# A change to a kernel

A Trainium2 kernel in Tile. Each change is traced through the code before it is run; then its result is given, and at the end why.

## The inputs

From the reference program:

~~~python
kernel_name = 'mk_conv_attn_hybrid_d2_conv_nhwc256_ae8ea6'
~~~

The reference program's inputs, by name, type and shape:

~~~text
x: float32 [4, 32, 96, 256]
L0_conv_t_in_w: float32 [1024, 256]
L0_conv_t_conv_w: float32 [512, 4]
L0_conv_t_conv_b: float32 [512]
L0_conv_t_xproj_w: float32 [48, 512]
L0_conv_t_dt_w: float32 [512, 16]
L0_conv_t_dt_b: float32 [512]
L0_conv_t_A_log: float32 [512, 16]
L0_conv_t_D: float32 [512]
L0_conv_t_out_w: float32 [256, 512]
L0_conv_d_in_w: float32 [1024, 256]
L0_conv_d_conv_w: float32 [512, 4]
L0_conv_d_conv_b: float32 [512]
L0_conv_d_xproj_w: float32 [48, 512]
L0_conv_d_dt_w: float32 [512, 16]
L0_conv_d_dt_b: float32 [512]
L0_conv_d_A_log: float32 [512, 16]
L0_conv_d_D: float32 [512]
L0_conv_d_out_w: float32 [256, 512]
L1_attn_Wt: float32 [256, 32]
L1_attn_Wx: float32 [256, 32]
L1_attn_bh: float32 [32]
L1_attn_Wa: float32 [32, 1]
L1_attn_ba: float32 [1]
L1_ffn_W_gat: float32 [256, 16]
L1_ffn_att_src: float32 [4, 4]
L1_ffn_att_dst: float32 [4, 4]
L1_ffn_b_gat: float32 [16]
L1_ffn_ln_gamma: float32 [16]
L1_ffn_ln_beta: float32 [16]
L1_ffn_W1: float32 [4, 256, 512]
L1_ffn_b1: float32 [4, 512]
L1_ffn_W2: float32 [4, 512, 256]
L1_ffn_b2: float32 [4, 256]
L1_ffn_edge_index: int32 [2, 1048576]
~~~

## The kernel

This version passes the check below. Parts that the changes do not touch are left out, as marked.

~~~python
from contextlib import ExitStack
import concourse.bass as bass
import concourse.tile as tile
from concourse import bass_isa, mybir
from concourse._compat import with_exitstack
F32 = mybir.dt.float32
I32 = mybir.dt.int32
AF = mybir.ActivationFunctionType
ALU = mybir.AluOpType
AX = mybir.AxisListType
PSUM = bass.MemoryType.PSUM
P = 128
B, NV, S, C = 4, 32, 96, 256
TOK = NV * S
M = B * TOK
NT = TOK // P
KC = C // P
DI, DS, DR, DCONV = 512, 16, 16, 4
EC = DI // P
GN_G = 32
T = 384
SG = 4
U_ATT = 32
R_ATT = P // U_ATT
JB = 512
NJ = TOK // JB
HEADS, NEXP, FF = 4, 4, 512
HF = HEADS * NEXP
NE = 1048576
ECH = 4
EW = NE // P // ECH
EU, EG = 64, 2
NH = M // P
SRC_BITS = 14
VALID = 1 << (2 * SRC_BITS)
ROW = HEADS + HF
def mamba_weights(nc, pool, w, name):
    t = {}
    def load(key, shape, ap):
        t[key] = pool.tile(shape, F32, tag=f"{name}_{key}", name=f"{name}_{key}")
        nc.sync.dma_start(t[key], ap)
    load("in", [P, KC, 2 * DI], w["in_wT"].rearrange("(k p) e -> p k e", p=P))
    load("conv", [P, EC, DCONV], w["conv_w"].rearrange("(c p) k -> p c k", p=P))
    load("convb", [P, EC], w["conv_b"])
    load("xproj", [P, EC, DR + 2 * DS], w["xproj_wT"].rearrange("(c p) f -> p c f", p=P))
    load("dt", [DR, DI], w["dt_wT"])
    load("dtb", [P, EC], w["dt_b"])
    load("A", [P, EC, DS], w["A_log"].rearrange("(c p) s -> p c s", p=P))
    load("D", [P, EC], w["D"])
    load("out", [P, EC, C], w["out_wT"].rearrange("(c p) d -> p c d", p=P))
    nc.scalar.activation(t["A"], t["A"], AF.Exp)
    nc.vector.tensor_scalar(t["A"], t["A"], -1.0, None, ALU.mult)
    return t
def mamba_block(nc, pools, w, ident, xin, L):
    wk, st, ps, ps_y = pools
    nseq = T // L
    xc = wk.tile([P, EC, T], F32, tag="xc", name="xc", bufs=2)
    zs = wk.tile([P, EC, T], F32, tag="zs", name="zs", bufs=2)
    for e in range(2 * EC):
        px = ps.tile([P, T], F32, tag="pp", name="px")
        for k in range(KC):
            nc.tensor.matmul(px, w["in"][:, k, e * P:(e + 1) * P], xin[:, k, :],
                             start=(k == 0), stop=(k == KC - 1))
        if e >= EC:
            nc.scalar.activation(zs[:, e - EC, :], px, AF.Silu)
            continue
        acc = xc[:, e, :]
        nc.scalar.activation(acc, px, AF.Identity, bias=w["convb"][:, e:e + 1],
                             scale=w["conv"][:, e, DCONV - 1:DCONV])
        a3 = acc.rearrange("p (q l) -> p q l", l=L)
        p3 = px.rearrange("p (q l) -> p q l", l=L)
        for j in range(1, DCONV):
            nc.vector.scalar_tensor_tensor(
                a3[:, :, j:], p3[:, :, :L - j], w["conv"][:, e, DCONV - 1 - j:DCONV - j],
                a3[:, :, j:], ALU.mult, ALU.add)
        nc.scalar.activation(acc, acc, AF.Silu)
    pd = ps.tile([P, T], F32, tag="pp", name="pd")
    NF = DR + 2 * DS
    for e in range(EC):
        nc.tensor.matmul(pd[:NF, :], w["xproj"][:, e, :], xc[:, e, :],
                         start=(e == 0), stop=(e == EC - 1))
    dbl = wk.tile([NF, T], F32, tag="dbl", name="dbl", bufs=2)
    nc.vector.tensor_copy(dbl, pd[:NF, :])
    dt = wk.tile([P, EC, T], F32, tag="dt", name="dt", bufs=2)
    for e in range(EC):
        pt = ps.tile([P, T], F32, tag="pp", name="pt")
        nc.tensor.matmul(pt, w["dt"][:, e * P:(e + 1) * P], dbl[:DR, :], start=True, stop=True)
        nc.vector.tensor_scalar(dt[:, e, :], pt, w["dtb"][:, e:e + 1], None, ALU.add)
    ua = st.tile([P, EC, T], F32, tag="dB", name="ua")
    ub = st.tile([P, EC, T], F32, tag="h", name="ub")
    nc.scalar.activation(ua, dt, AF.Abs)
    nc.scalar.activation(ua, ua, AF.Exp, scale=-1.0)
    nc.vector.tensor_scalar(ub, ua, 1.0, None, ALU.add)
    nc.vector.scalar_tensor_tensor(ua, ub, 1.0, ua, ALU.subtract, ALU.subtract)
    nc.scalar.activation(ub, ub, AF.Ln)
    nc.vector.tensor_tensor(ub, ub, ua, ALU.subtract)
    nc.vector.scalar_tensor_tensor(dt, dt, 0.0, ub, ALU.max, ALU.add)
    dtu = wk.tile([P, EC, T], F32, tag="dtu", name="dtu", bufs=1)
    nc.vector.tensor_tensor(dtu, dt, xc, ALU.mult)
    py = [ps_y.tile([P, T], F32, tag=f"py{e}", name=f"py{e}") for e in range(EC)]
    for g in range(DS // SG):
        bc = []
        for o, name in ((DR, "bB"), (DR + DS, "bC")):
            t = st.tile([P, SG, T], F32, tag=name, name=name)
            for s in range(SG):
                r = o + g * SG + s
                pb = ps.tile([P, T], F32, tag="pb", name="pb")
                nc.tensor.matmul(pb, ident[:NF, r:r + 1].to_broadcast([NF, P]), dbl,
                                 start=True, stop=True)
                nc.scalar.copy(t[:, s, :], pb)
            bc.append(t)
        for e in range(EC):
            dA = st.tile([P, SG, T], F32, tag="dA", name="dA")
            for s in range(SG):
                nc.scalar.activation(dA[:, s, :], dt[:, e, :], AF.Exp,
                                     scale=w["A"][:, e, g * SG + s:g * SG + s + 1])
            nc.gpsimd.memset(dA.rearrange("p s (q l) -> p (s q) l", l=L)[:, :, 0:1], 0.0)
            dB = st.tile([P, SG, T], F32, tag="dB", name="dB")
            mul = nc.gpsimd if e == EC - 1 else nc.vector
            mul.tensor_tensor(dB, bc[0], dtu[:, e, :].unsqueeze(1).to_broadcast([P, SG, T]),
                              ALU.mult)
            h = st.tile([P, SG, T], F32, tag="h", name="h")
            nc.vector.tensor_tensor_scan(
                h.rearrange("p s t -> p (s t)"), dA.rearrange("p s t -> p (s t)"),
                dB.rearrange("p s t -> p (s t)"), 0.0, ALU.mult, ALU.add)
            nc.vector.tensor_tensor(h, h, bc[1], ALU.mult)
            for s in range(SG):
                nc.tensor.matmul(py[e], ident, h[:, s, :], start=(g == 0 and s == 0),
                                 stop=(g == DS // SG - 1 and s == SG - 1))
    yv = wk.tile([P, EC, T], F32, tag="yv", name="yv", bufs=1)
    for e in range(EC):
        nc.vector.scalar_tensor_tensor(yv[:, e, :], xc[:, e, :], w["D"][:, e:e + 1], py[e],
                                       ALU.mult, ALU.add)
    nc.vector.tensor_tensor(yv, yv, zs, ALU.mult)
    return yv
def layer0(tc, ident, a, x1):
    nc = tc.nc
    with ExitStack() as ctx:
        const = ctx.enter_context(tc.tile_pool(name="l0c", bufs=1))
        xp = ctx.enter_context(tc.tile_pool(name="l0x", bufs=1))
        wk = ctx.enter_context(tc.tile_pool(name="l0w", bufs=1))
        st = ctx.enter_context(tc.tile_pool(name="l0s", bufs=2))
        ps = ctx.enter_context(tc.tile_pool(name="l0p", bufs=2, space=PSUM))
        ps_y = ctx.enter_context(tc.tile_pool(name="l0y", bufs=1, space=PSUM))
        pools = (wk, st, ps, ps_y)
        gavg = const.tile([P, P], F32, tag="gavg", name="gavg")
        nc.sync.dma_start(gavg, a["gavg"])
        eps = const.tile([P, 1], F32, tag="eps", name="eps")
        nc.vector.memset(eps, 1e-5)
        wt = mamba_weights(nc, const, a["t"], "t")
        wd = mamba_weights(nc, const, a["d"], "d")
        for b in range(B):
            xn = xp.tile([P, KC, TOK], F32, tag="xn", name="xn")
            NB = TOK // 512
            stats = wk.tile([P, KC, NB, 6], F32, tag="gst", name="gst")
            mv = wk.tile([P, KC, 2], F32, tag="gmv", name="gmv")
            for k in range(KC):
                nc.sync.dma_start(xn[:, k, :], a["xT"][k * P:(k + 1) * P, b, :])
                for i in range(NB):
                    nc.vector.bn_stats(stats[:, k, i, :], xn[:, k, i * 512:(i + 1) * 512])
                nc.vector.bn_aggr(mv[:, k, :], stats[:, k].rearrange("p n s -> p (n s)"))
            gm = wk.tile([P, KC], F32, tag="gm", name="gm")
            gv = wk.tile([P, KC], F32, tag="gv", name="gv")
            pg = ps.tile([P, T], F32, tag="pp", name="pg")
            nc.tensor.matmul(pg[:, :KC], gavg, mv[:, :, 0], start=True, stop=True)
            nc.vector.tensor_copy(gm, pg[:, :KC])
            nc.vector.tensor_tensor(gv, mv[:, :, 0], gm, ALU.subtract)
            nc.vector.tensor_tensor(gv, gv, gv, ALU.mult)
            nc.vector.tensor_tensor(gv, gv, mv[:, :, 1], ALU.add)
            pg2 = ps.tile([P, T], F32, tag="pp", name="pg2")
            nc.tensor.matmul(pg2[:, :KC], gavg, gv, start=True, stop=True)
            rs = wk.tile([P, KC], F32, tag="rs", name="rs")
            nc.scalar.activation(rs, pg2[:, :KC], AF.Sqrt, bias=eps)
            nc.vector.reciprocal(rs, rs)
            for k in range(KC):
                nc.vector.tensor_scalar(xn[:, k, :], xn[:, k, :], gm[:, k:k + 1], rs[:, k:k + 1],
                                        ALU.subtract, ALU.mult)
            xt = xp.tile([P, KC, S, NV], F32, tag="xt", name="xt")
            nv = T // S
            for i in range(TOK // T):
                yv = mamba_block(nc, pools, wt, ident, xn[:, :, i * T:(i + 1) * T], S)
                for k in range(KC):
                    po = ps.tile([P, T], F32, tag="pp", name="po")
                    for e in range(EC):
                        nc.tensor.matmul(po, wt["out"][:, e, k * P:(k + 1) * P], yv[:, e, :],
                                         start=(e == 0), stop=(e == EC - 1))
                    nc.scalar.copy(xt[:, k, :, i * nv:(i + 1) * nv].rearrange("p s v -> p v s"),
                                   po.rearrange("p (v s) -> p v s", s=S))
            ns = T // NV
            nq = P // NV
            xtf = xt.rearrange("p k s v -> p k (s v)")
            for i in range(TOK // T):
                xr = wk.tile([P, T // P, C], F32, tag="xr", name="xr", bufs=2)
                for q in range(T // P):
                    s0 = i * ns + q * nq
                    nc.sync.dma_start(xr[:, q, :],
                                      a["x"][b, :, s0:s0 + nq, :].rearrange("v s c -> s v c"))
                yv = mamba_block(nc, pools, wd, ident, xtf[:, :, i * T:(i + 1) * T], NV)
                for q in range(T // P):
                    s0 = i * ns + q * nq
                    po = ps.tile([P, T], F32, tag="pp", name="po2")
                    for e in range(EC):
                        nc.tensor.matmul(po[:, :C], yv[:, e, q * P:(q + 1) * P], wd["out"][:, e, :],
                                         start=(e == 0), stop=(e == EC - 1))
                    nc.vector.tensor_tensor(xr[:, q, :], xr[:, q, :], po[:, :C], ALU.add)
                    nc.sync.dma_start(x1[b, :, s0:s0 + nq, :].rearrange("v s c -> s v c"),
                                      xr[:, q, :])
def layer_norm_rows(nc, small, src, dst, eps):
    n = src.shape[1]
    stats = small.tile([P, n, 6], F32, tag="lst", name="lst")
    mv = small.tile([P, n, 2], F32, tag="lmv", name="lmv")
    rs = small.tile([P, n], F32, tag="lrs", name="lrs")
    for i in range(n):
        nc.vector.bn_stats(stats[:, i, :], src[:, i, :])
        nc.vector.bn_aggr(mv[:, i, :], stats[:, i, :])
    nc.scalar.activation(rs, mv[:, :, 1], AF.Sqrt, bias=eps)
    nc.vector.reciprocal(rs, rs)
    for i in range(n):
        nc.vector.tensor_scalar(dst[:, i, :], src[:, i, :], mv[:, i, 0:1], rs[:, i:i + 1],
                                ALU.subtract, ALU.mult)
def attention(tc, ident, a, x1, x2, xn2T, hall, adst):
    nc = tc.nc
    GQ = P // R_ATT
    with ExitStack() as ctx:
        const = ctx.enter_context(tc.tile_pool(name="atc", bufs=1))
        rows = ctx.enter_context(tc.tile_pool(name="atr", bufs=1))
        big = ctx.enter_context(tc.tile_pool(name="atb", bufs=9))
        one = ctx.enter_context(tc.tile_pool(name="ato", bufs=1))
        small = ctx.enter_context(tc.tile_pool(name="ats", bufs=2))
        ps_e = ctx.enter_context(tc.tile_pool(name="ate", bufs=1, space=PSUM))
        ps_t = ctx.enter_context(tc.tile_pool(name="att", bufs=1, space=PSUM))
        ps_v = ctx.enter_context(tc.tile_pool(name="atv", bufs=1, space=PSUM))
        def load(name, shape, ap):
            t = const.tile(shape, F32, tag=name, name=name)
            nc.sync.dma_start(t, ap)
            return t
        wt = load("wt_rep", [P, KC, P], a["wt_rep"].rearrange("(k p) m -> p k m", p=P))
        wx = load("wx_rep", [P, KC, P], a["wx_rep"].rearrange("(k p) m -> p k m", p=P))
        bh = load("bh_rep", [P, 1], a["bh_rep"])
        wa = load("wa_blk", [P, P // (4 * R_ATT), 32], a["wa_blk"])
        ba = load("ba_rep", [P, 1], a["ba_rep"])
        wg = load("wg", [P, KC, HF], a["W_gat"].rearrange("(k p) f -> p k f", p=P))
        asr = load("as_rep", [P, HF], a["as_rep"])
        adr = load("ad_rep", [P, HF], a["ad_rep"])
        eps = const.tile([P, 1], F32, tag="eps1", name="eps1")
        nc.vector.memset(eps, 1e-5)
        def transposed(rows_n):
            out = []
            for k in range(KC):
                t = big.tile([P, TOK], F32, tag="th", name=f"xT{k}")
                for q in range(NT // 4):
                    pt = ps_t.tile([P, JB], F32, tag="pt", name="pt")
                    for i in range(4):
                        nc.tensor.transpose(pt[:, i * P:(i + 1) * P],
                                            rows_n[:, q * 4 + i, k * P:(k + 1) * P], ident)
                    nc.any.tensor_copy(t[:, q * JB:(q + 1) * JB], pt)
                out.append(t)
            return out
        for b in range(B):
            xr = rows.tile([P, NT, C], F32, tag="xr", name="xr")
            src = x1[b].rearrange("v s c -> (v s) c").rearrange("(n p) c -> p n c", p=P)
            for q in range(4):
                n0, n1 = q * NT // 4, (q + 1) * NT // 4
                nc.sync.dma_start(xr[:, n0:n1, :], src[:, n0:n1, :])
            xn = rows.tile([P, NT, C], F32, tag="xnr", name="xnr")
            layer_norm_rows(nc, small, xr, xn, eps)
            xT = transposed(xn)
            krep = one.tile([P, TOK], F32, tag="krep", name="krep")
            qsel = one.tile([P, TOK // R_ATT], F32, tag="qsel", name="qsel")
            for j in range(NJ):
                cols = slice(j * JB, (j + 1) * JB)
                pq = ps_v.tile([P, JB], F32, tag="pv", name="pq")
                for k in range(KC):
                    nc.tensor.matmul(pq, wt[:, k, :], xT[k][:, cols], start=(k == 0),
                                     stop=(k == KC - 1))
                for r in range(R_ATT):
# ... lines 277 to 280 left out
                pk = ps_v.tile([P, JB], F32, tag="pv", name="pk")
                for k in range(KC):
                    nc.tensor.matmul(pk, wx[:, k, :], xT[k][:, cols], start=(k == 0),
                                     stop=(k == KC - 1))
                nc.vector.tensor_scalar(krep[:, cols], pk, bh, None, ALU.add)
            def scores(t, pe, k):
                th = []
                for cg in range(4):
                    tl = big.tile([P, TOK], F32, tag="th", name="th")
                    nc.scalar.activation(
                        tl, krep, AF.Tanh,
                        bias=qsel[:, t * GQ + cg * 8 + k:t * GQ + cg * 8 + k + 1])
                    th.append(tl)
                for j in range(NJ):
                    for cg in range(4):
                        nc.tensor.matmul(pe[cg * 32:(cg + 1) * 32, j, :], wa[:, k, :],
                                         th[cg][:, j * JB:(j + 1) * JB],
                                         start=(k == 0), stop=(k == 7))
            def softmax(pe):
                mx = small.tile([P, 1], F32, tag="mx", name="mx")
                nb = small.tile([P, 1], F32, tag="nb", name="nb")
                sm = small.tile([P, 1], F32, tag="sm", name="sm")
                nc.vector.tensor_reduce(mx, pe, AX.XY, ALU.max)
                nc.vector.tensor_tensor(mx, mx, ba, ALU.add)
                nc.vector.tensor_tensor(nb, ba, mx, ALU.subtract)
                pr = big.tile([P, TOK], F32, tag="th", name="pr")
                nc.scalar.activation(pr.rearrange("p (j x) -> p j x", x=JB), pe, AF.Exp, bias=nb,
                                     accum_out=sm)
                nc.vector.reciprocal(sm, sm)
                return pr, sm
            def weigh(pr, pT, q):
                pt = ps_t.tile([P, JB], F32, tag="pt", name="ptw")
                for i in range(4):
                    n = q * 4 + i
                    nc.tensor.transpose(pt[:, i * P:(i + 1) * P], pr[:, n * P:(n + 1) * P], ident)
                nc.vector.tensor_copy(pT[:, q * JB:(q + 1) * JB], pt)
            def values(t, pT, sm):
                pv = ps_v.tile([P, JB], F32, tag="pv", name="pv")
                for n in range(NT):
                    nc.tensor.matmul(pv[:, :C], pT[:, n * P:(n + 1) * P], xn[:, n, :],
                                     start=(n == 0), stop=(n == NT - 1))
                nc.vector.scalar_tensor_tensor(xr[:, t, :], pv[:, :C], sm, xr[:, t, :],
                                               ALU.mult, ALU.add)
            before = None
            for t in range(NT + 1):
                if t < NT:
                    pe = ps_e.tile([P, NJ, JB], F32, tag="pe", name="pe")
                for k in range(8):
                    if t < NT:
                        scores(t, pe, k)
                    if before is not None:
                        if k == 0:
                            pT = one.tile([P, TOK], F32, tag="pT", name="pT")
# ... lines 334 to 344 left out
            ph = ps_v.tile([P, JB], F32, tag="pv", name="ph")
# ... lines 346 to 351 left out
            tmp = one.tile([P, NT, HF], F32, tag="gtmp", name="gtmp")
# ... lines 353 to 358 left out
def pack_edges(tc, edges, packed, count):
# ... lines 360 to 363 left out
    with tc.tile_pool(name="pack", bufs=2) as p:
        def new(name, dtype=I32):
            return p.tile([P, EW], dtype, tag=name, name=name)
        for c in range(ECH):
# ... lines 368 to 386 left out
            for k in range(nbits):
                d = 1 << k
                mask = new("mask")
                nc.vector.tensor_scalar(mask, move, 31 - k, 31, shl, sar)
                def moved(x, to):
                    go, stay = new("go"), new("stay")
                    nc.vector.tensor_tensor(go, x, mask, ALU.bitwise_and)
                    nc.vector.tensor_tensor(stay, x, go, ALU.bitwise_xor)
                    nc.vector.tensor_tensor(to[:, :EW - d], stay[:, :EW - d], go[:, d:],
                                            ALU.bitwise_or)
                    nc.vector.tensor_scalar(to[:, EW - d:], stay[:, EW - d:], 0, None,
                                            ALU.bitwise_or)
                    return to
# ... lines 400 to 403 left out
def graph_gates(tc, a, hall, adst, tab_s, tab_d, gates):
    nc = tc.nc
    with ExitStack() as ctx:
        const = ctx.enter_context(tc.tile_pool(name="gc", bufs=1))
        def load(name, n):
            t = const.tile([P, n], F32, tag=name, name=name)
            nc.sync.dma_start(t, a[name])
            return t
        bg, lg, lb = load("bg_rep", HF), load("lg_rep", HF), load("lb_rep", HF)
        lanes = load("lanes", P)
        eps = const.tile([P, 1], F32, tag="eps2", name="eps2")
        nc.vector.memset(eps, 1e-5)
        top = const.tile([P, HEADS], F32, tag="top", name="top")
        topa = const.tile([P, HEADS], F32, tag="topa", name="topa")
        nc.vector.tensor_reduce(top, hall[:, :, 0:HEADS].rearrange("p n h -> p h n"), AX.X, ALU.max)
        nc.gpsimd.partition_all_reduce(topa, top, P, bass_isa.ReduceOp.max)
        def leaky(t):
            nc.vector.scalar_tensor_tensor(t, t, 0.2, t, ALU.mult, ALU.max)
        a_d, sh = adst[:, :, 0:HEADS], adst[:, :, HEADS:]
# ... lines 423 to 426 left out
        packed = const.tile([P, ECH, EW], I32, tag="packed", name="packed")
        count = const.tile([P, ECH], F32, tag="count", name="count")
        pack_edges(tc, a["edges"], packed, count)
        most = const.tile([P, ECH], F32, tag="most", name="most")
        nc.gpsimd.partition_all_reduce(most, count, P, bass_isa.ReduceOp.max)
        steps = const.tile([P, ECH], I32, tag="steps", name="steps")
        nc.vector.tensor_copy(steps, most)
        tiles = const.tile([P, NH], F32, tag="tiles", name="tiles")
        nc.vector.tensor_scalar(tiles, lanes[:, :NH], float(P), None, ALU.add)
        acc = const.tile([P, NH, ROW], F32, tag="acc", name="acc")
        def weighted(e, v, feats, n):
            nc.scalar.activation(v[:, :, HF:], e, AF.Exp)
            nc.vector.tensor_tensor(
                v[:, :, :HF].rearrange("p n (h x) -> p n h x", x=NEXP),
                feats.rearrange("p n (h x) -> p n h x", x=NEXP),
                v[:, :, HF:].unsqueeze(3).to_broadcast([P, n, HEADS, NEXP]), ALU.mult)
        es = const.tile([P, NH, HEADS], F32, tag="es", name="es")
# ... lines 444 to 447 left out
        with ExitStack() as lctx:
            p = lctx.enter_context(tc.tile_pool(name="gw", bufs=2))
            ps = lctx.enter_context(tc.tile_pool(name="gp", bufs=1, space=PSUM))
            NQ = NH // 4
            mask_s, mask_l = (1 << SRC_BITS) - 1, P - 1
            shr, band = ALU.logical_shift_right, ALU.bitwise_and
            for c in range(ECH):
                n = nc.values_load(steps[0:1, c:c + 1], min_val=0, max_val=EW)
                with tc.For_i(0, n, EU) as j:
                    pj = packed[:, c, bass.ds(j, EU)]
                    si = p.tile([P, EU], I32, tag="si", name="si")
                    di = p.tile([P, EU], I32, tag="di", name="di")
                    lh = p.tile([P, 2, EU], I32, tag="lh", name="lh")
                    lf = p.tile([P, 2, EU], F32, tag="lf", name="lf")
# ... lines 462 to 466 left out
                    pa = ps.tile([P, 4, JB], F32, tag="pa", name="pa")
                    for g in range(EU // EG):
                        cols = slice(g * EG, (g + 1) * EG)
                        gs = p.tile([P, EG, ROW], F32, tag="gs", name="gs", bufs=6)
                        gd = p.tile([P, EG, 2 * HEADS], F32, tag="gd", name="gd", bufs=6)
# ... lines 472 to 477 left out
                        e = p.tile([P, EG, HEADS], F32, tag="e", name="e")
                        v = p.tile([P, EG, ROW], F32, tag="v", name="v")
# ... lines 480 to 483 left out
                        ol = p.tile([P, EG, P], F32, tag="ol", name="ol")
                        oh = p.tile([P, EG, NH], F32, tag="oh", name="oh")
# ... lines 486 to 491 left out
                        rh = p.tile([P, EG, NH, ROW], F32, tag="rh", name="rh")
# ... lines 493 to 503 left out
        with tc.tile_pool(name="gf", bufs=1) as p:
            def new(name, shape):
                return p.tile(shape, F32, tag=name, name=name)
# ... lines 507 to 510 left out
            nc.vector.tensor_tensor(
                agg.rearrange("p n (h x) -> p n h x", x=NEXP),
                acc[:, :, :HF].rearrange("p n (h x) -> p n h x", x=NEXP),
                den.unsqueeze(3).to_broadcast([P, NH, HEADS, NEXP]), ALU.mult)
            def over_rows(t, row, op):
                nc.vector.tensor_tensor(t, t, row.unsqueeze(1).to_broadcast([P, NH, HF]), op)
            def over_features(t, col, op):
                nc.vector.tensor_tensor(t, t, col.unsqueeze(2).to_broadcast([P, NH, HF]), op)
            over_rows(agg, bg, ALU.add)
# ... lines 520 to 551 left out
def experts(tc, a, x2, xn2T, gates, out):
    nc = tc.nc
    FC = FF // P
    TB = 512
    NQ = TB // P
    with ExitStack() as ctx:
        const = ctx.enter_context(tc.tile_pool(name="fc", bufs=1))
        io = ctx.enter_context(tc.tile_pool(name="fi", bufs=2))
        hp = ctx.enter_context(tc.tile_pool(name="fh", bufs=2))
        ps_h = ctx.enter_context(tc.tile_pool(name="fp", bufs=4, space=PSUM))
        ps_o = ctx.enter_context(tc.tile_pool(name="fo", bufs=4, space=PSUM))
        w1 = const.tile([P, NEXP, KC, FF], F32, tag="w1", name="w1")
        w2 = const.tile([P, NEXP, FC, C], F32, tag="w2", name="w2")
# ... lines 565 to 567 left out
        b1 = const.tile([P, NEXP, FC], F32, tag="b1", name="b1")
        nc.sync.dma_start(b1, a["b1"])
        b2 = const.tile([P, NEXP, C], F32, tag="b2", name="b2")
        nc.sync.dma_start(b2, a["b2_rep"])
        for i in range(M // TB):
            rowsd = slice(i * TB, (i + 1) * TB)
            xt = io.tile([P, KC, TB], F32, tag="xt2", name="xt2")
            nc.sync.dma_start(xt, xn2T[:, :, rowsd].rearrange("k p m -> p k m"))
            y = io.tile([P, NQ, C], F32, tag="y", name="y")
            nc.sync.dma_start(y, x2[rowsd, :].rearrange("(n p) c -> p n c", p=P))
            for e in range(NEXP):
                h = hp.tile([P, FC, TB], F32, tag="h1", name="h1")
                for f in range(FC):
                    ph = ps_h.tile([P, TB], F32, tag="ph", name="ph")
# ... lines 582 to 585 left out
                for q in range(NQ):
                    po = ps_o.tile([P, TB], F32, tag="po", name="po3")
# ... lines 588 to 590 left out
                    o = io.tile([P, C], F32, tag="o", name="o", bufs=3)
# ... lines 592 to 597 left out
def hybrid_kernel(ctx, tc, a, out):
    nc = tc.nc
    dram = ctx.enter_context(tc.tile_pool(name="dram", bufs=1, space=bass.MemoryType.DRAM))
    x1 = dram.tile([B, NV, S, C], F32, tag="x1", name="x1")
    x2 = dram.tile([M, C], F32, tag="x2", name="x2")
    xn2T = dram.tile([KC, P, M], F32, tag="xn2T", name="xn2T")
    tab_s = dram.tile([M, ROW], F32, tag="tab_s", name="tab_s")
    tab_d = dram.tile([M, 2 * HEADS], F32, tag="tab_d", name="tab_d")
    keep = ctx.enter_context(tc.tile_pool(name="keep", bufs=1))
    ident = keep.tile([P, P], F32, tag="ident", name="ident")
    nc.sync.dma_start(ident, a["ident"])
    layer0(tc, ident, a, x1)
    keep2 = ctx.enter_context(tc.tile_pool(name="keep2", bufs=1))
    hall = keep2.tile([P, NH, ROW], F32, tag="hall", name="hall")
    adst = keep2.tile([P, NH, 2 * HEADS], F32, tag="adst", name="adst")
    gates = keep2.tile([P, NH, NEXP], F32, tag="gates", name="gates")
# ... lines 614 to 616 left out
def _layouts(inputs):
# ... lines 618 to 633 left out
    d["lanes"] = np.tile(np.arange(P, dtype=f), (P, 1))
    d["wt_rep"] = np.tile(g["L1_attn_Wt"], (1, R_ATT))
    d["wx_rep"] = np.tile(g["L1_attn_Wx"], (1, R_ATT))
    d["bh_rep"] = np.tile(g["L1_attn_bh"], R_ATT).reshape(P, 1)
    d["ba_rep"] = np.tile(g["L1_attn_ba"], P).reshape(P, 1)
# ... lines 639 to 645 left out
    for k, n in (("as_rep", "att_src"), ("ad_rep", "att_dst"), ("bg_rep", "b_gat"),
                 ("lg_rep", "ln_gamma"), ("lb_rep", "ln_beta")):
        d[k] = np.tile(g[p + n].reshape(1, HF), (P, 1))
    d["b1"] = g[p + "b1"].reshape(NEXP, FF // P, P).transpose(2, 0, 1)
    d["b2_rep"] = np.tile(g[p + "b2"][None], (P, 1, 1))
    d["edges"] = g[p + "edge_index"]
    return {k: np.ascontiguousarray(v) for k, v in d.items()}
def _arguments(ap):
    a = dict(ap)
    for m in "td":
        a[m] = {k[2:]: v for k, v in ap.items() if k.startswith(m + "_")}
    return a
def kernel(**inputs):
# ... lines 659 to 662 left out
    for name, v in _layouts(inputs).items():
        arrays[f"in_{name}"] = v
        ap[name] = nc.dram_tensor(f"in_{name}", v.shape, mybir.dt.from_np(v.dtype),
                                  kind="ExternalInput").ap()
    out = nc.dram_tensor("out_0", (M, C), F32, kind="ExternalOutput").ap()
# ... lines 668 to 672 left out
~~~

## The check

Each version is built for the chip and then run in the instruction-level simulator with its race detector on. The run must end, and the outputs must be finite and agree with the reference within bounds. A version can fail by a data race, a semaphore race, a deadlock, NaN or inf, wrong values, a read of memory that it has not written, or a refusal by the build. The simulator fills memory that was never written with NaN and refuses most reads of bytes that still belong to an earlier tile. Tile gives a tile its slot at its first write; tiles of one tag take their slots in the order in which the code first writes them, while other ready work may be reordered; a deadlock over slots is found when the kernel is built.

## Change 1, to the kernel above

~~~diff
--- before.py
+++ after.py
@@ -19,7 +19,10 @@
 EC = DI // P
 GN_G = 32
 T = 384
+NF = DR + 2 * DS
 SG = 4
+SP = 2
+EP = 2
 U_ATT = 32
 R_ATT = P // U_ATT
 JB = 512
@@ -42,7 +45,7 @@
     load("in", [P, KC, 2 * DI], w["in_wT"].rearrange("(k p) e -> p k e", p=P))
     load("conv", [P, EC, DCONV], w["conv_w"].rearrange("(c p) k -> p c k", p=P))
     load("convb", [P, EC], w["conv_b"])
-    load("xproj", [P, EC, DR + 2 * DS], w["xproj_wT"].rearrange("(c p) f -> p c f", p=P))
+    load("xproj", [P, EC, NF], w["xproj_wT"].rearrange("(c p) f -> p c f", p=P))
     load("dt", [DR, DI], w["dt_wT"])
     load("dtb", [P, EC], w["dt_b"])
     load("A", [P, EC, DS], w["A_log"].rearrange("(c p) s -> p c s", p=P))
@@ -50,161 +53,222 @@
     load("out", [P, EC, C], w["out_wT"].rearrange("(c p) d -> p c d", p=P))
     nc.scalar.activation(t["A"], t["A"], AF.Exp)
     nc.vector.tensor_scalar(t["A"], t["A"], -1.0, None, ALU.mult)
+    nc.vector.tensor_scalar(t["xproj"], t["xproj"], 0.5, None, ALU.mult)
+    b = t["xproj"][:, :, DR:DR + DS]
+    nc.vector.tensor_scalar(b, b, 0.5, None, ALU.mult)
+    nc.vector.tensor_scalar(t["D"], t["D"], 0.5, None, ALU.mult)
+    nc.vector.tensor_scalar(t["out"], t["out"], 0.5, None, ALU.mult)
     return t
-def mamba_block(nc, pools, w, ident, xin, L):
-    wk, st, ps, ps_y = pools
-    nseq = T // L
-    xc = wk.tile([P, EC, T], F32, tag="xc", name="xc", bufs=2)
-    zs = wk.tile([P, EC, T], F32, tag="zs", name="zs", bufs=2)
-    for e in range(2 * EC):
+def mamba_front(nc, m, w, blk, L):
+    wk, ps = m["wk"], m["ps"]
+    x = blk["x"]
+    dt = wk.tile([P, EC, T], F32, tag="dt", name="dt", bufs=2)
+    blk["dt"], blk["xc"] = dt, []
+    for e in range(EC):
         px = ps.tile([P, T], F32, tag="pp", name="px")
         for k in range(KC):
-            nc.tensor.matmul(px, w["in"][:, k, e * P:(e + 1) * P], xin[:, k, :],
+            nc.tensor.matmul(px, w["in"][:, k, e * P:(e + 1) * P], x(k),
                              start=(k == 0), stop=(k == KC - 1))
-        if e >= EC:
-            nc.scalar.activation(zs[:, e - EC, :], px, AF.Silu)
-            continue
-        acc = xc[:, e, :]
-        nc.scalar.activation(acc, px, AF.Identity, bias=w["convb"][:, e:e + 1],
-                             scale=w["conv"][:, e, DCONV - 1:DCONV])
+        acc = wk.tile([P, T], F32, tag="acc", name="acc", bufs=2)
+        nc.vector.tensor_scalar(acc, px, w["conv"][:, e, DCONV - 1:DCONV],
+                                w["convb"][:, e:e + 1], ALU.mult, ALU.add)
         a3 = acc.rearrange("p (q l) -> p q l", l=L)
         p3 = px.rearrange("p (q l) -> p q l", l=L)
         for j in range(1, DCONV):
             nc.vector.scalar_tensor_tensor(
                 a3[:, :, j:], p3[:, :, :L - j], w["conv"][:, e, DCONV - 1 - j:DCONV - j],
                 a3[:, :, j:], ALU.mult, ALU.add)
-        nc.scalar.activation(acc, acc, AF.Silu)
+        yield
+        xc = wk.tile([P, T], F32, tag="xc", name="xc", bufs=2 * EC)
+        nc.scalar.activation(xc, acc, AF.Tanh, scale=0.5)
+        nc.vector.scalar_tensor_tensor(xc, xc, 1.0, acc, ALU.add, ALU.mult)
+        blk["xc"].append(xc)
+        yield
     pd = ps.tile([P, T], F32, tag="pp", name="pd")
-    NF = DR + 2 * DS
     for e in range(EC):
-        nc.tensor.matmul(pd[:NF, :], w["xproj"][:, e, :], xc[:, e, :],
+        nc.tensor.matmul(pd[:NF, :], w["xproj"][:, e, :], blk["xc"][e],
                          start=(e == 0), stop=(e == EC - 1))
-    dbl = wk.tile([NF, T], F32, tag="dbl", name="dbl", bufs=2)
-    nc.vector.tensor_copy(dbl, pd[:NF, :])
-    dt = wk.tile([P, EC, T], F32, tag="dt", name="dt", bufs=2)
+    dbl = wk.tile([NF, T], F32, tag="dbl", name="dbl", bufs=1)
+    nc.scalar.copy(dbl, pd[:NF, :])
+    blk["bc"] = m["dram"].tile([2 * DS, T], F32, tag="bc", name="bc", bufs=3)
+    nc.sync.dma_start(blk["bc"], dbl[DR:, :])
+    yield
     for e in range(EC):
         pt = ps.tile([P, T], F32, tag="pp", name="pt")
         nc.tensor.matmul(pt, w["dt"][:, e * P:(e + 1) * P], dbl[:DR, :], start=True, stop=True)
         nc.vector.tensor_scalar(dt[:, e, :], pt, w["dtb"][:, e:e + 1], None, ALU.add)
-    ua = st.tile([P, EC, T], F32, tag="dB", name="ua")
-    ub = st.tile([P, EC, T], F32, tag="h", name="ub")
+        yield
+    ua = wk.tile([P, EC, T], F32, tag="ua", name="ua")
+    ub = wk.tile([P, EC, T], F32, tag="ub", name="ub")
     nc.scalar.activation(ua, dt, AF.Abs)
     nc.scalar.activation(ua, ua, AF.Exp, scale=-1.0)
     nc.vector.tensor_scalar(ub, ua, 1.0, None, ALU.add)
     nc.vector.scalar_tensor_tensor(ua, ub, 1.0, ua, ALU.subtract, ALU.subtract)
+    yield
     nc.scalar.activation(ub, ub, AF.Ln)
     nc.vector.tensor_tensor(ub, ub, ua, ALU.subtract)
     nc.vector.scalar_tensor_tensor(dt, dt, 0.0, ub, ALU.max, ALU.add)
-    dtu = wk.tile([P, EC, T], F32, tag="dtu", name="dtu", bufs=1)
-    nc.vector.tensor_tensor(dtu, dt, xc, ALU.mult)
-    py = [ps_y.tile([P, T], F32, tag=f"py{e}", name=f"py{e}") for e in range(EC)]
-    for g in range(DS // SG):
-        bc = []
-        for o, name in ((DR, "bB"), (DR + DS, "bC")):
-            t = st.tile([P, SG, T], F32, tag=name, name=name)
-            for s in range(SG):
-                r = o + g * SG + s
-                pb = ps.tile([P, T], F32, tag="pb", name="pb")
-                nc.tensor.matmul(pb, ident[:NF, r:r + 1].to_broadcast([NF, P]), dbl,
-                                 start=True, stop=True)
-                nc.scalar.copy(t[:, s, :], pb)
-            bc.append(t)
-        for e in range(EC):
-            dA = st.tile([P, SG, T], F32, tag="dA", name="dA")
-            for s in range(SG):
-                nc.scalar.activation(dA[:, s, :], dt[:, e, :], AF.Exp,
-                                     scale=w["A"][:, e, g * SG + s:g * SG + s + 1])
-            nc.gpsimd.memset(dA.rearrange("p s (q l) -> p (s q) l", l=L)[:, :, 0:1], 0.0)
-            dB = st.tile([P, SG, T], F32, tag="dB", name="dB")
-            mul = nc.gpsimd if e == EC - 1 else nc.vector
-            mul.tensor_tensor(dB, bc[0], dtu[:, e, :].unsqueeze(1).to_broadcast([P, SG, T]),
-                              ALU.mult)
-            h = st.tile([P, SG, T], F32, tag="h", name="h")
-            nc.vector.tensor_tensor_scan(
-                h.rearrange("p s t -> p (s t)"), dA.rearrange("p s t -> p (s t)"),
-                dB.rearrange("p s t -> p (s t)"), 0.0, ALU.mult, ALU.add)
-            nc.vector.tensor_tensor(h, h, bc[1], ALU.mult)
-            for s in range(SG):
-                nc.tensor.matmul(py[e], ident, h[:, s, :], start=(g == 0 and s == 0),
-                                 stop=(g == DS // SG - 1 and s == SG - 1))
-    yv = wk.tile([P, EC, T], F32, tag="yv", name="yv", bufs=1)
-    for e in range(EC):
-        nc.vector.scalar_tensor_tensor(yv[:, e, :], xc[:, e, :], w["D"][:, e:e + 1], py[e],
-                                       ALU.mult, ALU.add)
-    nc.vector.tensor_tensor(yv, yv, zs, ALU.mult)
-    return yv
+    yield
+def mamba_back(nc, m, w, ident, blk, L, step):
+    wk, st, ps = m["wk"], m["st"], m["ps"]
+    x, dt = blk["x"], blk["dt"]
+    out = []
+    for e0 in range(0, EC, EP):
+        es = range(e0, e0 + EP)
+        py, dtu, zs = {}, {}, {}
+        for e in es:
+            py[e] = m["ps_y"].tile([P, T], F32, tag=f"py{e - e0}", name="py")
+            dtu[e] = wk.tile([P, T], F32, tag="dtu", name="dtu", bufs=2)
+            nc.gpsimd.tensor_tensor(dtu[e], dt[:, e, :], blk["xc"][e], ALU.mult)
+        for g in range(DS // SG):
+            bc = []
+            for o, name in ((0, "bB"), (DS, "bC")):
+                t = st.tile([P, SG, T], F32, tag=name, name=name)
+                row = blk["bc"][o + g * SG:o + (g + 1) * SG, :]
+                nc.sync.dma_start(t, row.unsqueeze(0).to_broadcast([P, SG, T]))
+                bc.append(t)
+            for e in es:
+                dB = st.tile([P, SG, T], F32, tag="dB", name="dB")
+                nc.gpsimd.tensor_tensor(dB, bc[0], dtu[e].unsqueeze(1).to_broadcast([P, SG, T]),
+                                        ALU.mult)
+                for s0 in range(0, SG, SP):
+                    dA = m["dA"][m["turn"] % 2]
+                    m["turn"] += 1
+                    for s in range(SP):
+                        i = g * SG + s0 + s
+                        nc.scalar.activation(
+                            dA[:, s * T:(s + 1) * T].rearrange("p (q l) -> p q l", l=L)[:, :, 1:],
+                            dt[:, e, :].rearrange("p (q l) -> p q l", l=L)[:, :, 1:],
+                            AF.Exp, scale=w["A"][:, e, i:i + 1])
+                    h = st.tile([P, SP, T], F32, tag="h", name="h", bufs=3)
+                    nc.vector.tensor_tensor_scan(
+                        h.rearrange("p s t -> p (s t)"), dA[:, :SP * T],
+                        dB[:, s0:s0 + SP, :].rearrange("p s t -> p (s t)"), 0.0,
+                        ALU.mult, ALU.add)
+                    nc.vector.tensor_tensor(h, h, bc[1][:, s0:s0 + SP, :], ALU.mult)
+                    for s in range(SP):
+                        i = g * SG + s0 + s
+                        nc.tensor.matmul(py[e], ident, h[:, s, :], start=(i == 0),
+                                         stop=(i == DS - 1))
+                step()
+        for e in es:
+            pz = ps.tile([P, T], F32, tag="pp", name="pz")
+            for k in range(KC):
+                nc.tensor.matmul(pz, w["in"][:, k, DI + e * P:DI + (e + 1) * P], x(k),
+                                 start=(k == 0), stop=(k == KC - 1))
+            zs = wk.tile([P, T], F32, tag="zs", name="zs", bufs=2)
+            nc.scalar.activation(zs, pz, AF.Tanh, scale=0.5)
+            nc.vector.scalar_tensor_tensor(zs, zs, 1.0, pz, ALU.add, ALU.mult)
+            yv = wk.tile([P, T], F32, tag="yv", name="yv", bufs=EC + 1)
+            nc.vector.scalar_tensor_tensor(yv, blk["xc"][e], w["D"][:, e:e + 1], py[e],
+                                           ALU.mult, ALU.add)
+            nc.vector.tensor_tensor(yv, yv, zs, ALU.mult)
+            out.append(yv)
+    return out
 def layer0(tc, ident, a, x1):
     nc = tc.nc
     with ExitStack() as ctx:
         const = ctx.enter_context(tc.tile_pool(name="l0c", bufs=1))
-        xp = ctx.enter_context(tc.tile_pool(name="l0x", bufs=1))
         wk = ctx.enter_context(tc.tile_pool(name="l0w", bufs=1))
         st = ctx.enter_context(tc.tile_pool(name="l0s", bufs=2))
         ps = ctx.enter_context(tc.tile_pool(name="l0p", bufs=2, space=PSUM))
         ps_y = ctx.enter_context(tc.tile_pool(name="l0y", bufs=1, space=PSUM))
-        pools = (wk, st, ps, ps_y)
+        ps_a = ctx.enter_context(tc.tile_pool(name="l0a", bufs=1, space=PSUM))
+        dram = ctx.enter_context(tc.tile_pool(name="l0d", bufs=1, space=bass.MemoryType.DRAM))
+        m = {"wk": wk, "st": st, "ps": ps, "ps_y": ps_y, "dram": dram, "turn": 0}
+        m["dA"] = [ps_a.tile([P, -(-SP * T // 512) * 512], F32, tag=f"dA{i}", name=f"dA{i}") for i in range(2)]
         gavg = const.tile([P, P], F32, tag="gavg", name="gavg")
         nc.sync.dma_start(gavg, a["gavg"])
         eps = const.tile([P, 1], F32, tag="eps", name="eps")
         nc.vector.memset(eps, 1e-5)
-        wt = mamba_weights(nc, const, a["t"], "t")
-        wd = mamba_weights(nc, const, a["d"], "d")
+        gm = const.tile([P, KC, B], F32, tag="gm", name="gm")
+        gr = const.tile([P, KC, B], F32, tag="gr", name="gr")
+        HB = TOK // 2
+        NB = HB // 512
         for b in range(B):
-            xn = xp.tile([P, KC, TOK], F32, tag="xn", name="xn")
-            NB = TOK // 512
-            stats = wk.tile([P, KC, NB, 6], F32, tag="gst", name="gst")
             mv = wk.tile([P, KC, 2], F32, tag="gmv", name="gmv")
+            gv = wk.tile([P, KC], F32, tag="gv", name="gv")
             for k in range(KC):
-                nc.sync.dma_start(xn[:, k, :], a["xT"][k * P:(k + 1) * P, b, :])
-                for i in range(NB):
-                    nc.vector.bn_stats(stats[:, k, i, :], xn[:, k, i * 512:(i + 1) * 512])
-                nc.vector.bn_aggr(mv[:, k, :], stats[:, k].rearrange("p n s -> p (n s)"))
-            gm = wk.tile([P, KC], F32, tag="gm", name="gm")
-            gv = wk.tile([P, KC], F32, tag="gv", name="gv")
+                stats = wk.tile([P, 2, NB, 6], F32, tag="gst", name="gst")
+                for i in range(2):
+                    xs = st.tile([P, SG * T], F32, tag="dB", name="xs")
+                    nc.sync.dma_start(xs, a["xT"][k * P:(k + 1) * P, b, i * HB:(i + 1) * HB])
+                    for j in range(NB):
+                        nc.vector.bn_stats(stats[:, i, j, :], xs[:, j * 512:(j + 1) * 512])
+                nc.vector.bn_aggr(mv[:, k, :], stats.rearrange("p i n s -> p (i n s)"))
             pg = ps.tile([P, T], F32, tag="pp", name="pg")
             nc.tensor.matmul(pg[:, :KC], gavg, mv[:, :, 0], start=True, stop=True)
-            nc.vector.tensor_copy(gm, pg[:, :KC])
-            nc.vector.tensor_tensor(gv, mv[:, :, 0], gm, ALU.subtract)
+            nc.vector.tensor_copy(gm[:, :, b], pg[:, :KC])
+            nc.vector.tensor_tensor(gv, mv[:, :, 0], gm[:, :, b], ALU.subtract)
             nc.vector.tensor_tensor(gv, gv, gv, ALU.mult)
             nc.vector.tensor_tensor(gv, gv, mv[:, :, 1], ALU.add)
             pg2 = ps.tile([P, T], F32, tag="pp", name="pg2")
             nc.tensor.matmul(pg2[:, :KC], gavg, gv, start=True, stop=True)
-            rs = wk.tile([P, KC], F32, tag="rs", name="rs")
-            nc.scalar.activation(rs, pg2[:, :KC], AF.Sqrt, bias=eps)
-            nc.vector.reciprocal(rs, rs)
-            for k in range(KC):
-                nc.vector.tensor_scalar(xn[:, k, :], xn[:, k, :], gm[:, k:k + 1], rs[:, k:k + 1],
-                                        ALU.subtract, ALU.mult)
-            xt = xp.tile([P, KC, S, NV], F32, tag="xt", name="xt")
-            nv = T // S
-            for i in range(TOK // T):
-                yv = mamba_block(nc, pools, wt, ident, xn[:, :, i * T:(i + 1) * T], S)
+            nc.scalar.activation(gr[:, :, b], pg2[:, :KC], AF.Sqrt, bias=eps)
+        nc.vector.reciprocal(gr, gr)
+        ns, nv, nq = T // NV, T // S, P // NV
+        NBLK = TOK // T
+        xt = [dram.tile([KC, P, NV, S], F32, tag="xt", name="xt", bufs=2) for _ in range(B)]
+        weights = {way: mamba_weights(nc, const, a[way], way) for way in "td"}
+        def begin(b, way, i):
+            blk = {"b": b, "way": way, "i": i, "L": S if way == "t" else NV}
+            if i == 0:
+                for t in m["dA"]:
+                    nc.vector.memset(
+                        t[:, :SP * T].rearrange("p (q l) -> p q l", l=blk["L"])[:, :, 0:1], 0.0)
+            xin = wk.tile([P, KC, T], F32, tag="xin", name="xin", bufs=3)
+            blk["w"] = weights[way]
+            if way == "t":
+                for k in range(KC):
+                    nc.sync.dma_start(xin[:, k, :], a["xT"][k * P:(k + 1) * P, b, i * T:(i + 1) * T])
+                    nc.vector.tensor_scalar(xin[:, k, :], xin[:, k, :], gm[:, k, b:b + 1],
+                                            gr[:, k, b:b + 1], ALU.subtract, ALU.mult)
+                blk["x"] = lambda k: xin[:, k, :]
+            else:
+                for k in range(KC):
+                    nc.sync.dma_start(xin[:, k, :].rearrange("p (v s) -> p v s", s=ns),
+                                      xt[b][k, :, :, i * ns:(i + 1) * ns])
+                blk["x"] = lambda k: xin[:, k, :].rearrange("p (v s) -> p s v", s=ns)
+            yield blk
+            yield from mamba_front(nc, m, blk["w"], blk, blk["L"])
+        def end(blk, yv):
+            b, i, w = blk["b"], blk["i"], blk["w"]
+            if blk["way"] == "t":
                 for k in range(KC):
                     po = ps.tile([P, T], F32, tag="pp", name="po")
                     for e in range(EC):
-                        nc.tensor.matmul(po, wt["out"][:, e, k * P:(k + 1) * P], yv[:, e, :],
+                        nc.tensor.matmul(po, w["out"][:, e, k * P:(k + 1) * P], yv[e],
                                          start=(e == 0), stop=(e == EC - 1))
-                    nc.scalar.copy(xt[:, k, :, i * nv:(i + 1) * nv].rearrange("p s v -> p v s"),
-                                   po.rearrange("p (v s) -> p v s", s=S))
-            ns = T // NV
-            nq = P // NV
-            xtf = xt.rearrange("p k s v -> p k (s v)")
-            for i in range(TOK // T):
-                xr = wk.tile([P, T // P, C], F32, tag="xr", name="xr", bufs=2)
-                for q in range(T // P):
-                    s0 = i * ns + q * nq
-                    nc.sync.dma_start(xr[:, q, :],
-                                      a["x"][b, :, s0:s0 + nq, :].rearrange("v s c -> s v c"))
-                yv = mamba_block(nc, pools, wd, ident, xtf[:, :, i * T:(i + 1) * T], NV)
-                for q in range(T // P):
-                    s0 = i * ns + q * nq
-                    po = ps.tile([P, T], F32, tag="pp", name="po2")
-                    for e in range(EC):
-                        nc.tensor.matmul(po[:, :C], yv[:, e, q * P:(q + 1) * P], wd["out"][:, e, :],
-                                         start=(e == 0), stop=(e == EC - 1))
-                    nc.vector.tensor_tensor(xr[:, q, :], xr[:, q, :], po[:, :C], ALU.add)
-                    nc.sync.dma_start(x1[b, :, s0:s0 + nq, :].rearrange("v s c -> s v c"),
-                                      xr[:, q, :])
+                    xo = wk.tile([P, T], F32, tag="xo", name="xo", bufs=2)
+                    nc.scalar.copy(xo, po)
+                    nc.sync.dma_start(xt[b][k, :, i * nv:(i + 1) * nv, :],
+                                      xo.rearrange("p (v s) -> p v s", s=S))
+                return
+            for q in range(T // P):
+                s0 = i * ns + q * nq
+                xr = wk.tile([P, C], F32, tag="xr", name="xr", bufs=3)
+                nc.sync.dma_start(xr, a["x"][b, :, s0:s0 + nq, :].rearrange("v s c -> s v c"))
+                po = ps.tile([P, T], F32, tag="pp", name="po2")
+                for e in range(EC):
+                    nc.tensor.matmul(po[:, :C], yv[e][:, q * P:(q + 1) * P], w["out"][:, e, :],
+                                     start=(e == 0), stop=(e == EC - 1))
+                nc.vector.tensor_tensor(xr, xr, po[:, :C], ALU.add)
+                nc.sync.dma_start(x1[b, :, s0:s0 + nq, :].rearrange("v s c -> s v c"), xr)
+        order = [(b, way, i) for b in range(B) for way in "td" for i in range(NBLK)]
+        ahead = None
+        for n, key in enumerate(order):
+            if ahead is None:
+                ahead = begin(*key)
+                blk = next(ahead)
+            for _ in ahead:
+                pass
+            now, ahead = blk, None
+            if n + 1 < len(order) and (key[1], order[n + 1][1]) != ("t", "d"):
+                ahead = begin(*order[n + 1])
+                blk = next(ahead)
+            yv = mamba_back(nc, m, now["w"], ident, now, now["L"],
+                            lambda: next(ahead, None) if ahead is not None else None)
+            end(now, yv)
 def layer_norm_rows(nc, small, src, dst, eps):
     n = src.shape[1]
     stats = small.tile([P, n, 6], F32, tag="lst", name="lst")
~~~

### Trace

1. Hunks in order:
- Constants: `NF` = 48, `SP` = 2 and `EP` = 2 become globals.
- `mamba_weights`: `xproj` is scaled by 0.5, its B columns by 0.5 again, and `D` and `out` by 0.5.
- `mamba_front`: a generator. Tags pp, acc (2), xc (8), dbl (1), dt (2), ua, ub; DRAM tag bc (3).
- `mamba_back`: tags pp, py0, py1, dtu (2), bB, bC, dB, h (3), zs (2), yv (5).
- `layer0` statistics: slices `xs` on tag dB; `gm`, `gr` are [P, KC, B].
- `begin`/`end`/driver: tags xin (3), xo (2), xr (3), pp, DRAM tag xt (2), and look-ahead by one block.

2. Does the scaling preserve the function? silu(a) = 0.5·a·(1+tanh(a/2)). `nc.vector.scalar_tensor_tensor(xc, xc, 1.0, acc, ALU.add, ALU.mult)` gives 2·silu. The 0.5 on `xproj` restores the dt rows and C rows. The B rows carry 0.25, so B is halved, and `dtu` = dt·2u, so their product is dt·u·B. `D`·0.5 times 2u is D·u. `zs` is 2·silu(z), and `out`·0.5 removes it. Every factor cancels.

3. PSUM banks. `-(-SP * T // 512) * 512` is 1024 columns, 4 KiB, 2 banks; two dA tiles take 4. The pp tag takes 2 and py0, py1 take 2. The total is 8 of 8, and tag pb is gone. The s=1 write covers columns 384 to 767 and crosses column 512. The one-bank rule belongs to a matmul output, and this writer is ScalarE with fp32. The access stays inside the 1024 columns. For a ScalarE write spanning two banks the Trainium skill does not say it is refused, so a small doubt about the build remains.

4. Who writes dA before the scan? ACT writes `[:, :, 1:]` of each segment. Column 0 of each comes from the memset in `begin` at i == 0. For (b=0, t, 0), L=96: columns 0, 96, ..., 672 are zeroed in both tiles; ACT fills the other 760 of 768. The scan reads `dA[:, :SP * T]`, exactly those 768.

5. Do the zeros survive a change of L? At t to d the test `(key[1], order[n + 1][1]) != ("t", "d")` blocks look-ahead, so the L=32 memset follows the last t back. At d to t of the next batch, `next(ahead)` runs before the last d block's back. That early memset zeroes multiples of 96, a subset of the multiples of 32 already zero. The d block's ACT writes never touch multiples of 32. The next t block rewrites 32 and 64 within each segment and keeps multiples of 96. The early call does no harm.

6. dA alternation: `m["turn"] % 2` selects tiles 0, 1, 0, 1. The third turn's ACT writes must wait for the first scan's read. Both are accesses of one tracked tile, so the dependency and its semaphore are generated, also where ScalarE and VectorE share a bank.

7. Operand legality. The scan has dA in PSUM and dB in SBUF. `zs` with `pz`, and `xc` with `py[e]`, have one PSUM tensor each. The conv has `p3` in PSUM and `a3` in SBUF. GpSimd sees `dt`, `xc`, `bc[0]` and `dtu`, all SBUF. The second SBUF input starts at partition 0 in each case. `memset` into PSUM is VectorE with fp32. The DMA of `dbl[DR:, :]` moves 32 partitions of SBUF to a [32, T] DRAM tile. No illegal operand appears.

8. Accumulation: for each e, i runs 0..15 through g, s0, s, with start at 0 and stop at 15. py0 and py1 occupy different banks, so one start does not clear the other's bits. Front matmuls interleaved by `step()` go to the pp banks only. The second pair's py0 waits for the first pair's `yv` read, which is earlier in the code.

9. Slots under look-ahead. Block n holds 4 xc and one dt; block n+1 takes the other 4 and the other dt. Block n+2 starts after back n has been emitted. acc is consumed before the next acc. Each pp tile has all its readers emitted before the next generator yield, so no pp tile waits on later work. yv: four live plus one; the second yv of the next block needs `end(now, yv)`, already emitted. dtu: pair 2 waits for pair 1's dB products, also earlier. xin needs 2 of 3. `step()` runs 2·4·2 = 16 times against 15 later yields, and `for _ in ahead` drains any remainder. Could a slot wait point forward? In every tag it points back.

10. DRAM xt. t block i writes `xt[b][k, :, i * nv:(i + 1) * nv, :]`, 4 rows of v; blocks 0..7 cover v 0..31. d block i reads all v for s in i·12..i·12+11. All eight writes precede (d, 0) in the code, and the tile's tracked dependencies put semaphore waits on them, which the Trainium skill's DMA page asks for rather than queue order.

11. Column order. The d view is `"p (v s) -> p s v"` with s=12: index s·32+v, matching L=32 sequences over v. In `end`, 128 columns are 4 s by 32 v, starting at i·12+q·4, which matches x and x1. The moving operand is [P, 12, 32] against output [P, 384], equal counts of 384, under 512. Whether the builder insists on equal ranks is not shown. Passing code does multiply a strided moving operand `mv[:, :, 0]`, but its rank is equal, so that is only partial support.

12. Closures: `xin` is local to each `begin` generator, so each `blk["x"]` keeps its own tile, and the z matmuls in the back read the right one. The lambda over `ahead` sees the current generator, which is what is intended.

13. Statistics: HB = 1536, NB = 3, two halves give 6 groups of 512 each, and bn_aggr takes 36 values. `xs` is 6144 bytes, equal to a dB slot. `gm[:, :, b]` is written for every b before the first `begin`; `reciprocal(gr, gr)` follows all four Sqrt writes.

14. Space: the two 24 KiB tiles xn and xt leave SBUF; the remaining pools total roughly 145 KiB, well inside.

15. Weighing: no fault was found. The riskiest new access is the scan's read of dA columns 0, 32, 96 and so on after an early memset. It closes on the look-ahead exclusion and on the subset of multiples in step 5. Doubt remains for builder rules on the [P, 12, 32] operand and the bank-crossing ACT write. The forecast is that the version will pass.

Verdict before the run: it passes the check (chance of passing: 82 in 100).

### Result

The version passed the check. It also gave the right result on a Trainium2 chip.

## Why change 1 passed

A near version deadlocked:

~~~text
DeadlockException: Deadlock detected!
Tile t_in_6913 (needed by I-6914, InstDMACopy from kernel.py::44) is waiting for a slot of tag 'w_in' of pool 'l0c' (bufs=1); all of that tag's slots are held by d_in_3722.
Tile t_A_6925 (needed by I-6926, InstDMACopy from kernel.py::44) is waiting for a slot of tag 'w_A' of pool 'l0c' (bufs=1); all of that tag's slots are held by d_A_3734.
Tile t_D_6927 (needed by I-6928, InstDMACopy from kernel.py::44) is waiting for a slot of tag 'w_D' of pool 'l0c' (bufs=1); all of that tag's slots are held by d_D_3736.
[cut]
~~~

From that version to this one:

~~~diff
--- before.py
+++ after.py
@@ -41,5 +41,5 @@
     t = {}
     def load(key, shape, ap):
-        t[key] = pool.tile(shape, F32, tag=f"w_{key}", name=f"{name}_{key}")
+        t[key] = pool.tile(shape, F32, tag=f"{name}_{key}", name=f"{name}_{key}")
         nc.sync.dma_start(t[key], ap)
     load("in", [P, KC, 2 * DI], w["in_wT"].rearrange("(k p) e -> p k e", p=P))
@@ -99,6 +99,6 @@
         nc.vector.tensor_scalar(dt[:, e, :], pt, w["dtb"][:, e:e + 1], None, ALU.add)
         yield
-    ua = m["st"].tile([P, EC, T], F32, tag="dB", name="ua")
-    ub = m["st"].tile([P, EC, T], F32, tag="dB", name="ub")
+    ua = wk.tile([P, EC, T], F32, tag="ua", name="ua")
+    ub = wk.tile([P, EC, T], F32, tag="ub", name="ub")
     nc.scalar.activation(ua, dt, AF.Abs)
     nc.scalar.activation(ua, ua, AF.Exp, scale=-1.0)
@@ -210,9 +210,8 @@
         NBLK = TOK // T
         xt = [dram.tile([KC, P, NV, S], F32, tag="xt", name="xt", bufs=2) for _ in range(B)]
-        weights = {}
+        weights = {way: mamba_weights(nc, const, a[way], way) for way in "td"}
         def begin(b, way, i):
             blk = {"b": b, "way": way, "i": i, "L": S if way == "t" else NV}
             if i == 0:
-                weights[way] = mamba_weights(nc, const, a[way], way)
                 for t in m["dA"]:
                     nc.vector.memset(
~~~

The change issues the next block's front inside the current back through `step()`. The last d block of a batch therefore overlaps the next batch's `begin(b, "t", 0)`, since only t to d is excluded. At that point the d weights are still needed: `w["A"]` in the Exp calls, `w["in"]` in the z matmuls, `w["D"]` in `yv` and `w["out"]` in `end`. The line that keeps this safe is `weights = {way: mamba_weights(nc, const, a[way], way) for way in "td"}`, with tags `f"{name}_{key}"`. Both sets are loaded once into slots that are never reused.

The near version loaded in `begin` under `w_{key}` with `bufs=1`. Its message has `t_in_6913` waiting for `d_in_3722`, and `t_A_6925` and `t_D_6927` waiting likewise. The message does not print the closing edge. A likely one is that the front's `px` needs `t_in` and precedes the back's `pz` in tag `pp`, while `pz` must read `d_in` before its slot is freed. The diff also moves `ua` and `ub` out of tag `dB`. There they were written before later `dB` tiles of the back, so they may have closed a second loop: those `dB` tiles wait for `ua`, and `ua` needs the new weights. The printed part of the message names only weight tags, and the run does not test the two edits separately.

The check's text states that same-tag tiles are first written in code order, and the message shows the new weights waiting for slots that the old weights still hold. That a slot stays held until its tile's last readers are done is inferred from these. The kernel before the change also loaded both sets once under separate tags and had no look-ahead.

The trace in hindsight. Step 9 decided it: no slot wait may point forward under look-ahead where the old tile's last readers themselves wait for work that needs the new tile. Its statement "In every tag it points back" holds for this version, and its 16 `step()` calls against 15 later yields recount correctly. Its list omits the weight tags, however, and step 15 names the dA zeros as the riskiest access, so the place where the near version broke was never examined by name.



Step 14's "roughly 145 KiB" recounts to about 145.5 KiB. The result settles the doubts left open in steps 3 and 11: the build accepts the ScalarE write across two banks and the [P, 12, 32] moving operand, and the chip run was also right. No step rested on left-out lines.

To carry over. When a generator issues the next block's work inside the current one, check every `bufs=1` tag that both touch, weights included, for a new tile placed before the old tile's last readers.
